# A change to a kernel

A Trainium2 kernel in raw Bass. Each change is traced through the code before it is run; then its result is given, and at the end why.

## The inputs

From the reference program:

~~~python
kernel_name = 'mk_gnn_resnorm_d2_gnn_r8_8b49ae'
~~~

The reference program's inputs, by name, type and shape:

~~~text
x: float32 [12500, 64]
src: int32 [400000]
dst: int32 [400000]
edge_attr_32: float32 [400000, 32]
L0_gnn_W1n: float32 [64, 128]
L0_gnn_b1n: float32 [128]
L0_gnn_W2n: float32 [128, 64]
L0_gnn_b2n: float32 [64]
L0_gnn_W1e: float32 [32, 64]
L0_gnn_b1e: float32 [64]
L0_gnn_W2e: float32 [64, 64]
L0_gnn_b2e: float32 [64]
L0_gnn_res_w: float32 [1]
L0_gnn_dp_scale: float32 [1]
L0_gnn_gamma: float32 [64]
L0_gnn_beta: float32 [64]
L1_gnn_W: float32 [64, 64]
L1_gnn_b: float32 [64]
~~~

## The kernel

This version passes the check below. Parts that the changes do not touch are left out, as marked.

~~~python
import concourse.bass as bass
from concourse import mybir
from contextlib import ExitStack
def gnn_two_layers(nc, x, src, dst, edge_attr, W1n, b1n, W2n, b2n, W1e, b1e, W2e, b2e,
                   res_w, dp_scale, gamma, beta, W, b, out):
    f32, i32, bf16 = mybir.dt.float32, mybir.dt.int32, mybir.dt.bfloat16
    ALU, ACT, AX = mybir.AluOpType, mybir.ActivationFunctionType, mybir.AxisListType
    P = 128
    N, D = x.shape
    E, DE = edge_attr.shape
    HN = W1n.shape[1]
    EPS = 1e-5
    SLOPE = 0.1
    K = 25
    GE = K * P
    G = E // GE
    assert G * GE == E and HN == P and D == 64 and DE == 32
    B = -(-N // P)
    NL = N - (B - 1) * P
    R = D + 2
    Q = 4
    S = -(-K // Q)
    W_OF = [min(Q, K - Q * s) for s in range(S)]
    BIAS = 2 * S
    BP = B
# ... lines 26 to 29 left out
    with ctx:
        def sb(name, shape, dt=f32):
            return ctx.enter_context(nc.sbuf_tensor(name, shape, dt))
        def sem(name):
            return ctx.enter_context(nc.semaphore(name))
        node_rows = nc.dram_tensor("node_rows", [BP * P, D], f32).ap()
        hop_rows = nc.dram_tensor("hop_rows", [BP * P, D], f32).ap()
# ... lines 37 to 48 stand in the diff
        ea = sb("ea", [P, 2, K, DE])
        eaT = sb("eaT", [P, 4, P])
        hb = sb("hb", [P, 4, 2 * P])
# ... lines 52 to 58 stand in the diff
        bucket = sb("bucket", [P, 2, K], i32)
# ... lines 60 to 65 stand in the diff
        upper = sb("upper", [P, P], bf16)
        upper_f = sb("upper_f", [P, P])
        counts_T = sb("counts_T", [P, P])
        ones_b = sb("ones_b", [P, P], bf16)
        zeros_b = sb("zeros_b", [1, 512], bf16)
# ... lines 71 to 92 left out
        dinv = sb("dinv", [P, BP])
        place = sb("place", [P, 2, B])
        thr = sb("thr", [P, 2])
        cmp_w = sb("cmp_w", [P, 2, B])
# ... lines 97 to 102 stand in the diff
        s_turn = {k: sem(f"{k}_turns") for k in ("sync", "gpsimd", "vector")}
        s_fill = sem("fills_landed")
# ... lines 105 to 120 left out
        s_n2 = sem("node_layer2_done")
        s_nc = sem("node_rows_copied")
# ... lines 123 to 129 stand in the diff
        s_eb = sem("edge_bias_done")
        s_lk = sem("edge_leaky_done")
        s_l2 = sem("edge_layer2_done")
        s_b3 = sem("edge_bias_parts_made")
        s_msg = sem("messages_made")
        s_bk = sem("bucket_ids_made")
        s_ob = sem("buckets_marked")
        s_hist = sem("buckets_counted")
        s_total = sem("bucket_totals_ready")
        s_rows = [[sem(f"rows_gathered{q}_{s}") for s in range(S)] for q in range(2)]
# ... lines 140 to 145 left out
        s_m4 = [sem(f"node_marks{i}") for i in range(S)]
        s_u4 = [sem(f"node_marks_used{i}") for i in range(S)]
        s_sel = sem("group_rows_selected")
# ... lines 149 to 151 left out
        s_pa = sem("ranks_ready")
# ... lines 153 to 155 left out
        s_pr = sem("positions_summed")
        s_pi = sem("positions_rounded")
# ... lines 158 to 168 stand in the diff
        s_h2 = sem("h2_made")
        s_hT = sem("h2_transposed")
        s_hTs = sem("h2_transpose_copied")
        s_lin = sem("last_product_done")
        s_res = sem("residual_added")
        s_fin = sem("output_made")
# ... lines 175 to 183 stand in the diff
            return g * S + s
        def through(n):
            return n + (1 + BIAS)
# ... lines 187 to 198 left out
        def tiles(s):
            return slice(Q * s, Q * s + W_OF[s])
        def over(e, count, body, apart=0):
# ... lines 202 to 206 left out
                body(i, i * 2 + 1, 1)
            if count % 2:
# ... lines 209 to 214 stand in the diff
            both = e.value_load(rng_d[0:1, which, bass.ds(g, 1)], min_val=0, max_val=257 * (B - 1))
            return (e.snap(both & 255, min_val=0, max_val=B - 1),
                    e.snap(both >> 8, min_val=0, max_val=B - 1))
        N_LOADS = 21
        src_flat = src_i[:, :, :].rearrange("p g k -> p (g k)")
        dst_flat = dst_i[:, :, :].rearrange("p g k -> p (g k)")
        H_flat = H_all[:, :, :].rearrange("p b f -> p (b f)")
        def src_cols(g):
            return src_flat[:, bass.ds(g * K, K)]
        def dst_cols(g):
            return dst_flat[:, bass.ds(g * K, K)]
# ... lines 226 to 286 stand in the diff
        @block.sync
        def _(e):
            e.dma_start(dst_g[0:G, :], dst.rearrange("(g e) -> g e", e=GE)).then_inc(s_dg, 16)
# ... lines 290 to 292 left out
            e.dma_start(X[0:NL, B - 1, :], x[(B - 1) * P:N, :]).then_inc(s_xld, 16)
            for i_sb, i_dr in ((src_i, src), (dst_i, dst)):
                e.dma_start(i_sb[:, :, :], i_dr.rearrange("(g p k) -> p g k", p=P, k=K)).then_inc(s_ids, 16)
            def spread_ranges(n):
# ... lines 297 to 300 left out
                e.dma_start(rng_d[0:1, n, 0:G], range_dram[n:n + 1, 0:G]).then_inc(s_rngld[n], 16)
# ... lines 302 to 314 left out
            def load_features(i, g, q):
                first = e.snap(g * GE)
# ... lines 317 to 320 left out
                e.wait_ge(s_msg, through(step(g - 2, S - 1)))
                e.sem_inc(s_turn["sync"], 1)
# ... lines 323 to 327 left out
            def load_dst_row(i, g, q):
                first = e.snap(g * GE)
                e.wait_ge(s_pi, g + 1)
                e.dma_start(dst_row[:, q, :], dst[bass.ds(first, GE)]
                            .rearrange("(a e) -> a e", a=1).to_broadcast([P, GE])).then_inc(s_row[q], 16)
            over_groups(e, load_dst_row)
            for q in range(2):
# ... lines 335 to 347 stand in the diff
            e.dma_start(out[(B - 1) * P:N, :], H[0:NL, B - 1, :]).then_inc(s_out, 16)
            e.wait_ge(s_out, 32)
        @block.gpsimd
        def _(e):
            e.memset(ident[:, :], 0.0).then_inc(s_fill, 1)
            e.memset(upper_f[:, :], 1.0).then_inc(s_fill, 1)
# ... lines 354 to 363 stand in the diff
            e.iota(thr[:, 0:1], [[0, 1]], base=0, channel_multiplier=GE, **lanes)
            e.iota(thr[:, 1:2], [[0, 1]], base=GE - 1, channel_multiplier=GE, **lanes)
            e.wait_ge(s_fill, 3)
            e.affine_select(out=ident[:, :], in_=ident[:, :], compare_op=ALU.not_equal, fill=1.0,
                            base=0, pattern=[[-1, P]], channel_multiplier=1)
            e.affine_select(out=upper[:, :], in_=ones_b[:, :], compare_op=ALU.is_gt, fill=0.0,
                            base=0, pattern=[[1, P]], channel_multiplier=-1)
            e.affine_select(out=upper_f[:, :], in_=upper_f[:, :], compare_op=ALU.is_gt, fill=0.0,
                            base=0, pattern=[[1, P]], channel_multiplier=-1).then_inc(s_const, 1)
            e.wait_ge(s_ids, 32)
            def gather_nodes(i, g, q):
                e.wait_ge(s_msg, through(step(g - 2, S - 1)))
                e.wait_ge(s_idx[q], (i + 1) * 16)
                e.wait_ge(s_nst, 16)
                e.sem_inc(s_turn["gpsimd"], 1)
                for k in range(K):
# ... lines 380 to 382 left out
                    ).then_inc(s_rows[q][k // Q], 16)
            over_groups(e, gather_nodes)
            def scatter_rows(i, g, q):
                e.wait_ge(s_rec, g + 2)
                e.wait_ge(s_pi, g + 3)
                e.sem_inc(s_turn["gpsimd"], 1)
                for k in range(K):
                    e.indirect_dma_start(
                        out=sorted_rows,
# ... lines 392 to 400 stand in the diff
                    e.indirect_dma_start(
                        out=rows[:, q, k, :], out_offset=None, in_=hop_rows,
                        in_offset=bass.IndirectOffsetOnAxis(ap=idx[:, q, k:k + 1], axis=0),
                    ).then_inc(s_rows6[q], 16)
            over_groups(e, gather_hop)
        @block.scalar
        def _(e):
# ... lines 408 to 435 left out
            e.sem_inc(s_eb, BIAS)
            def copy_transpose(g, s):
                w = W_OF[s] * DE
                e.wait_ge(s_tp, through(step(g, s)))
                e.wait_ge(s_l1, through(before4(g, s)))
                nc.scalar.activation(eaT[0:w, s % 4, :], bank[0][0:w, 0:P], ACT.Copy).then_inc(s_tc, 1)
            def add_bias(g, s):
                parts, cols = (P, 2 * P) if W_OF[s] == Q else (D, P)
                e.wait_ge(s_l1, through(step(g, s)))
                e.wait_ge(s_lk, through(before4(g, s)))
                nc.scalar.activation(hb[0:parts, s % 4, 0:cols], hidden(s)[0:parts, 0:cols],
                                     ACT.Identity, bias=b1e_c[0:parts, :]).then_inc(s_eb, 1)
            copy_transpose(0, 0)
            copy_transpose(0, 1)
# ... lines 450 to 462 stand in the diff
            for n in range(3):
                deviation(n)
            e.sem_inc(s_rec, 1)
            def rows_out(i, g, q):
                if not isinstance(i, int) or i > 0:
                    e.wait_ge(s_sc[q], i * (16 * K))
                nc.scalar.activation(msg[:, q, :, D:D + 1].bitcast(i32), src_cols(g).unsqueeze(2), ACT.Copy)
                nc.scalar.activation(msg[:, q, :, D + 1:R].bitcast(i32), dst_cols(g).unsqueeze(2), ACT.Copy)
                e.wait_ge(s_sel, g + 1)
                for c in range(4):
                    w = min(8, K - 8 * c)
                    last = nc.scalar.activation(
                        msg[:, q, 8 * c:8 * c + w, 0:D],
# ... lines 476 to 486 stand in the diff
                                            ACT.Copy)
            last.then_inc(s_wTs, 1)
            e.sem_inc(s_hTs, 2)
            def h2_copies(i, j, q):
                e.wait_ge(s_hT, pair_through(j))
                e.wait_ge(s_lin, pair_through(j - 2))
                nc.scalar.activation(eaT[:, q, :], bank[0][:, q * P:(q + 1) * P],
                                     ACT.Copy).then_inc(s_hTs, 1)
            over(e, NP, h2_copies)
# ... lines 496 to 508 stand in the diff
            e.wait_ge(s_const, 1)
            e.wait_ge(s_load, 16 * N_LOADS)
            def node_network(i, j, q):
                e.wait_ge(s_xr[q], (i + 1) * 16 if not (isinstance(j, int) and j == NP - 1) else (i + 2) * 16)
# ... lines 513 to 518 left out
                for h in range(2):
                    mm = nc.tensor.matmul(bank[1 + q][:, h * P:(h + 1) * P], w1n[:, h, :],
                                          eaT[:, q, :], start=True, stop=True)
                mm.then_inc(s_n1, 1)
                e.wait_ge(s_nl, pair_through(j))
                e.wait_ge(s_nc, pair_through(j - 2))
                for h in range(2):
                    o = bank[3 + q][:, h * D:(h + 1) * D]
                    nc.tensor.matmul(o, ones_f[:, :], b2n_r[:, :], start=True, stop=False)
                    mm = nc.tensor.matmul(o, hl[:, q, h * P:(h + 1) * P], w2n[:, :], start=False, stop=True)
# ... lines 529 to 535 stand in the diff
                e.wait_ge(s_tc, through(step(g, s) - 1))
                nc.tensor.transpose(bank[0][0:w, 0:P],
                                    ea[:, q, tiles(s), :].rearrange("p k f -> p (k f)"), ident[:, :])\
                    .then_inc(s_tp, 1)
            def layer1(g, s):
                e.wait_ge(s_tc, through(step(g, s)))
                e.wait_ge(s_eb, through(before(g, s)))
                o = hidden(s)
                if W_OF[s] == Q:
                    for h in range(2):
                        mm = nc.tensor.matmul(o[:, h * P:(h + 1) * P], w1e[:, h, :], eaT[:, s % 4, :],
                                              start=True, stop=True)
                else:
                    mm = nc.tensor.matmul(o[0:D, 0:P], w1e[0:DE, 0, 0:D], eaT[0:DE, s % 4, :],
                                          start=True, stop=True)
                mm.then_inc(s_l1, 1)
            def layer2(g, s):
# ... lines 553 to 558 left out
                if w == Q:
                    for h in range(2):
                        mm = nc.tensor.matmul(o[:, h * P:(h + 1) * P], hl[:, s % 4, h * P:(h + 1) * P],
                                              w2e[:, :, :].rearrange("p t f -> p (t f)"),
                                              start=False, stop=(h == 1))
                else:
                    mm = nc.tensor.matmul(o[:, 0:D], hl[0:D, s % 4, 0:P], w2e[0:D, 0, :],
# ... lines 566 to 574 left out
            def edge_network(i, g, q):
                for s in range(S):
# ... lines 577 to 583 left out
                    e.wait_ge(s_ob, through(step(g, s)))
                    for k in range(W_OF[s]):
# ... lines 586 to 593 stand in the diff
            nc.tensor.matmul(bank[4][:, 0:B], counts_T[0:B, :], upper_f[0:B, 0:B], start=True, stop=True)\
                .then_inc(s_bases, 1)
            e.wait_ge(s_g1, 1)
            def select_rows(i, g, q):
# ... lines 598 to 601 left out
                with e.Fori(lo, hi + 1) as blk:
                    n = e.snap(seen4)
                    blk = a_block(blk)
# ... lines 605 to 613 stand in the diff
                    mm = nc.tensor.matmul(bank[c][:, :], ones_b[0:1, :], zeros_b[:, :], start=False, stop=True)
                mm.then_inc(s_sel, 1)
                for s in range(S):
                    w = W_OF[s]
                    rank = bank[4 + s % 2][:, 0:(Q + 1) * B].rearrange("p (k b) -> p k b", b=B)
                    e.wait_ge(s_ob4, through(step(g, s)))
                    e.wait_ge(s_pl, through(before(g, s)))
                    nc.tensor.matmul(rank[:, 0:w + 1, :], ones_b[0:1, :], zeros_b[:, 0:(w + 1) * B],
                                     start=True, stop=False)
                    for k in range(w):
# ... lines 624 to 626 left out
                        mm = nc.tensor.matmul(rank[:, k + 1:w + 1, :], ones_b[:, :],
                                              ob[:, s % 3, k:k + 1, :].to_broadcast([P, n, B]),
                                              start=False, stop=(k == w - 1))
# ... lines 630 to 646 stand in the diff
            e.wait_ge(s_wTs, 1)
            def last_product(i, j, q):
                e.wait_ge(s_h2, pair_through(j))
                e.wait_ge(s_hTs, pair_through(j - 2))
                nc.tensor.transpose(bank[0][:, q * P:(q + 1) * P],
                                    hb[:, q, 0:P], ident[:, :]).then_inc(s_hT, 1)
                e.wait_ge(s_hTs, pair_through(j))
                e.wait_ge(s_res, pair_through(j - 2))
                for h in range(2):
                    o = bank[1 + q][:, h * D:(h + 1) * D]
                    nc.tensor.matmul(o, ones_f[:, :], b_r[:, :], start=True, stop=False)
                    mm = nc.tensor.matmul(o, eaT[:, q, :], wT[:, h, :],
                                          start=False, stop=True)
                mm.then_inc(s_lin, 1)
            over(e, NP, last_product)
        @block.vector
        def _(e):
            done = [0]
            def link(ins):
# ... lines 666 to 678 stand in the diff
                    op0=ALU.mult, op1=ALU.add))
                nc.vector.tensor_copy(rng_i[0:G, 0:1], rng_f[0:G, 0:1]).then_inc(s_rngd, 1)
            for s_of, n in ((s_nl, 2), (s_nc, 2), (s_lk, BIAS), (s_msg, BIAS), (s_ob, BIAS), (s_ob4, BIAS),
# ... lines 682 to 689 stand in the diff
            nc.vector.memset(wT[:, :, :], 0.0)
            nc.vector.memset(X[:, B - 1, :], 0.0)
            nc.vector.memset(ea[:, :, :, :], 0.0).then_inc(s_wzero, 1)
            e.wait_ge(s_dg, 16)
            link(nc.vector.tensor_reduce(rng_f[0:G, 0:1], dst_g[0:G, :], AX.X, ALU.min))
            link(nc.vector.tensor_reduce(rng_f[0:G, 1:2], dst_g[0:G, :], AX.X, ALU.max))
# ... lines 696 to 701 stand in the diff
                e.wait_ge(s_n2, pair_through(j - 2))
                nc.vector.scalar_tensor_tensor(out=hl[:, q, :], in0=hb[:, q, :], scalar=SLOPE,
                                               in1=hb[:, q, :], op0=ALU.mult, op1=ALU.max).then_inc(s_nl, 1)
# ... lines 705 to 728 left out
            def leaky(g, s):
                parts, cols = (P, 2 * P) if W_OF[s] == Q else (D, P)
                e.wait_ge(s_eb, through(step(g, s)))
                e.wait_ge(s_l2, through(before4(g, s)))
                nc.vector.scalar_tensor_tensor(
                    out=hl[0:parts, s % 4, 0:cols], in0=hb[0:parts, s % 4, 0:cols], scalar=SLOPE,
                    in1=hb[0:parts, s % 4, 0:cols], op0=ALU.mult, op1=ALU.max).then_inc(s_lk, 1)
            leaky(0, 0)
            def messages(i, g, q):
                def message(s):
                    w = W_OF[s]
                    e.wait_ge(s_l2, through(step(g, s)))
                    e.wait_ge(s_rows[q][s], (i + 1) * (16 * w))
                    nc.vector.tensor_tensor(msg[:, q, tiles(s), 0:D],
                                            edge_out(s)[:, 0:w * D].rearrange("p (k f) -> p k f", f=D),
                                            rows[:, q, tiles(s), :], ALU.mult).then_inc(s_msg, 1)
# ... lines 745 to 750 stand in the diff
                    e.wait_ge(s_hist, through(before(g, s)))
                    mark_buckets(s, q, s_ob)
# ... lines 753 to 762 stand in the diff
            def norm(t, to, squares, n):
                link(nc.vector.tensor_reduce(mean[:, :], t, AX.X, ALU.add))
# ... lines 765 to 782 left out
            norm(U[:, :, :], U[:, :, :], H[:, :, :], 1)
            link(nc.vector.tensor_tensor(U[:, :, :], U[:, :, :], gam[:, :].unsqueeze(1).to_broadcast(wide), ALU.mult))
# ... lines 785 to 792 stand in the diff
            link(nc.vector.tensor_copy(place[:, 0, :], bank[4][:, 0:B]))
# ... lines 794 to 798 left out
            e.sem_inc(s_g1, 1)
            def marks_and_places(i, g, q):
                e.wait_ge(s_row[q], (i + 1) * 16)
                by_tile = dst_row[:, q, :].rearrange("p (e k) -> p k e", k=K)
                lo, hi = block_range(e, g, 0)
                with e.Fori(lo, hi + 1) as blk:
                    n = e.snap(seen4)
# ... lines 806 to 812 stand in the diff
                nc.vector.tensor_scalar(bucket[:, q, :], src_cols(g), 7, None,
                                        ALU.arith_shift_right).then_inc(s_bk4, 1)
                e.wait_ge(s_bk4, g + 1)
                e.wait_ge(s_pr, through(step(g, 0) - 1))
                mark_buckets(0, q, s_ob4, 3)
                def add_places(s):
# ... lines 819 to 821 left out
                    e.wait_ge(s_pa, through(step(g, s)))
                    e.wait_ge(s_run, through(step(g, s) - 1))
                    e.wait_ge(s_pl, through(step(g, s) - 1))
                    nc.vector.tensor_tensor(after, now, rank[:, w, :], ALU.add).then_inc(s_run, 1)
                    e.wait_ge(s_pr, through(step(g, s) - 3))
# ... lines 827 to 837 left out
                for s in range(S + 2):
                    if s < S:
                        add_places(s)
                    if s + 1 < S:
                        if s + 1 >= 3:
                            e.wait_ge(s_pm, through(step(g, s + 1) - 3))
# ... lines 844 to 848 left out
                e.wait_ge(s_pr, through(step(g, S - 1)))
# ... lines 850 to 855 stand in the diff
                nc.vector.tensor_copy(src_cols(g).unsqueeze(2), msg[:, q, :, D:D + 1].bitcast(i32))
# ... lines 857 to 875 stand in the diff
                h2 = hb[:, q, 0:P].rearrange("p (b f) -> p b f", f=D)
                e.wait_ge(s_hT, pair_through(j - 2))
                nc.vector.tensor_tensor(h2, H[:, pair, :], U[:, pair, :], ALU.add).then_inc(s_ha, 1)
                e.wait_ge(s_ha, j + 1)
                nc.vector.tensor_tensor(h2, h2, dinv[:, pair].unsqueeze(2).to_broadcast([P, 2, D]),
                                        ALU.mult).then_inc(s_h2, 1)
                e.wait_ge(s_lin, pair_through(j))
# ... lines 883 to 888 left out
            e.sem_inc(s_fin, 1)
# ... lines 890 to 906 left out
~~~

## The check

Each version is built for the chip and then run in the instruction-level simulator with its race detector on. The run must end, and the outputs must be finite and agree with the reference within bounds. A version can fail by a data race, a semaphore race, a deadlock, NaN or inf, wrong values, a read of memory that it has not written, or a refusal by the build. The simulator fills memory that was never written with NaN and refuses most reads of bytes that still belong to an earlier tile.

## Change 1, to the kernel above

~~~diff
--- before.py
+++ after.py
@@ -37,12 +37,13 @@
         sorted_rows = nc.dram_tensor("sorted_rows", [E, R], f32).ap()
         range_dram = nc.dram_tensor("range_dram", [2, P], i32).ap()
         X = sb("X", [P, BP, D])
+        PARTS_W = 2 * K * 3 * R // 2
         TAB_W = max((B + 1) * (D + 1), 2 * GE)
-        tab = sb("tab", [P, TAB_W])
+        tab = sb("tab", [P, max(TAB_W, PARTS_W)])
         agg0 = tab[:, 0:B * (D + 1)].rearrange("p (b f) -> p b f", f=D + 1)
         dst_row = tab[:, 0:2 * GE].bitcast(i32).rearrange("p (q e) -> p q e", q=2)
         U = sb("U", [P, BP, D])
-        H_all = sb("H", [P, B + 1, D])
+        H_all = sb("H", [P, max(B + 1, -(-PARTS_W // D)), D])
         H = H_all[:, 0:B, :]
         src_i = sb("src_i", [P, G, K], i32)
         dst_i = sb("dst_i", [P, G, K], i32)
@@ -52,7 +53,7 @@
         hl = sb("hl", [P, 4, 2 * P])
         rows = sb("rows", [P, 2, K, D])
         msg = sb("msg", [P, 2, K, R])
-        OH = sb("OH", [P, K, P])
+        OH = sb("OH", [P, K, 2 * P], bf16)
         ob = sb("ob", [P, 3, Q, B], bf16)
         rank_w = sb("rank_w", [P, 3, Q, B])
         idx = sb("idx", [P, 2, K], i32)
@@ -60,6 +61,8 @@
         pos_f = sb("pos_f", [P, 2, K])
         pos_i = sb("pos_i", [P, 2, K], i32)
         iota_n = sb("iota_n", [P, P])
+        iota_2 = sb("iota_2", [P, 2 * P], bf16)
+        local = sb("local", [P, 2, K])
         block0 = sb("block0", [P, B + 1])
         node_id = sb("node_id", [P, BP])
         ident = sb("ident", [P, P])
@@ -97,6 +100,15 @@
         rng_f = sb("rng_f", [P, 2])
         rng_i = sb("rng_i", [P, 2], i32)
         dst_g = OH[:, :, :].rearrange("p k e -> p (k e)").bitcast(i32)
+        OH4 = OH[:, :, 0:P]
+        parts_2 = H_all[:, :, :].rearrange("p b f -> p (b f)")[:, 0:PARTS_W].bitcast(bf16)\
+            .rearrange("p (q k t f) -> p q k t f", q=2, k=K, t=3)
+        parts_56 = tab[:, 0:PARTS_W].bitcast(bf16).rearrange("p (q k t f) -> p q k t f", q=2, k=K, t=3)
+        g1_hi = rows[:, :, :, :].rearrange("p q k f -> p (q k f)")[:, 0:B * D // 2].bitcast(bf16)\
+            .rearrange("p (b f) -> p b f", f=D)
+        g1_low = H_all[:, :, :].rearrange("p b f -> p (b f)")[:, 0:B * D].bitcast(bf16)\
+            .rearrange("p (t b f) -> p t b f", t=2, f=D)
+        g1_parts = [g1_hi, g1_low[:, 0], g1_low[:, 1]]
         rng_d = sb("rng_d", [1, 2, P], i32)
         bank = [ctx.enter_context(nc.psum_tensor(f"bank{i}", [P, 512], f32)) for i in range(6)]
         sums = ctx.enter_context(nc.psum_tensor("sums", [P, 2, 512], f32))
@@ -123,7 +135,7 @@
         s_nst = sem("node_rows_stored")
         s_ea = [sem(f"edge_features_in{q}") for q in range(2)]
         s_idx = [sem(f"src_indices_in{q}") for q in range(2)]
-        s_ix6 = sem("dst_indices_copied")
+        s_ix6 = [sem(f"dst_indices_in{q}") for q in range(2)]
         s_tp = sem("edge_transposed")
         s_tc = sem("edge_transpose_copied")
         s_l1 = sem("edge_layer1_done")
@@ -158,11 +170,10 @@
         s_sc = [sem(f"rows_scattered{q}") for q in range(2)]
         s_m = [sem(f"sorted_rows_in{q}") for q in range(2)]
         s_srt = sem("sorted_ids_kept")
-        s_free5 = sem("stage5_group_summed")
+        s_zero = sem("sums_zeroed")
         s_g2 = sem("hop_rows_made")
         s_g2st = sem("hop_rows_stored")
         s_rows6 = [sem(f"hop_rows_gathered{q}") for q in range(2)]
-        s_free6 = sem("stage6_group_summed")
         s_wT = sem("W_transposed")
         s_wTs = sem("W_transpose_copied")
         s_ha = sem("hop_sum_with_loop")
@@ -175,9 +186,16 @@
         s_out = sem("output_stored")
         class Visits:
             def __init__(self, tag):
-                self.marks = [sem(f"{tag}_marks{s}") for s in range(S)]
-                self.used = [sem(f"{tag}_used{s}") for s in range(S)]
-                self.added = sem(f"{tag}_added")
+                self.high = sem(f"{tag}_high_parts_made")
+                self.rest1 = sem(f"{tag}_first_rest_made")
+                self.mid = sem(f"{tag}_middle_parts_made")
+                self.rest2 = sem(f"{tag}_second_rest_made")
+                self.low = sem(f"{tag}_low_parts_made")
+                self.done = sem(f"{tag}_group_summed")
+        s_local = sem("visit_local_ids_made")
+        s_marks = [sem(f"visit_marks{s}") for s in range(S)]
+        s_used = [sem(f"visit_marks_used{s}") for s in range(S)]
+        s_added = sem("visit_added")
         v2, v5, v6 = Visits("dst"), Visits("src1"), Visits("src2")
         block = ctx.enter_context(nc.Block())
         def step(g, s):
@@ -209,6 +227,8 @@
                 body(count // 2, count - 1, 0)
         def over_groups(e, body, apart=0):
             over(e, G, body, apart)
+        def group_before(i, g, q):
+            return None if isinstance(g, int) and g == 0 else (g - 1, 1 - q)
         def pair_through(j):
             return j + 3
         def block_range(e, g, which):
@@ -226,61 +246,93 @@
         def a_block(value):
             return nc.s_assert_within(value, 0, B - 1, skip_runtime_bounds_check_because=
                                       "the ranges hold block numbers of the nodes of edges")
+        def make_high(e, v, g, q, data, parts, signal=True):
+            i = nc.scalar.activation(parts, data, ACT.Copy)
+            if signal:
+                i.then_inc(v.high, 1)
+        def make_rest1(e, v, g, data, parts):
+            e.wait_ge(v.high, g + 3)
+            nc.vector.tensor_tensor(data, data, parts[:, :, 0, 0:D], ALU.subtract).then_inc(v.rest1, 1)
+        def make_mid(e, v, g, data, parts):
+            e.wait_ge(v.rest1, g + 1)
+            nc.scalar.activation(parts[:, :, 1, 0:D], data, ACT.Copy).then_inc(v.mid, 1)
+        def make_rest2(e, v, g, data, parts):
+            e.wait_ge(v.mid, g + 1)
+            nc.vector.tensor_tensor(data, data, parts[:, :, 1, 0:D], ALU.subtract).then_inc(v.rest2, 1)
+        def make_low(e, v, g, data, parts):
+            e.wait_ge(v.rest2, g + 1)
+            nc.scalar.activation(parts[:, :, 2, 0:D], data, ACT.Copy).then_inc(v.low, 1)
         def mark_and_add(e, v, regs, g, q, which, ids, table, width):
             seen, last_blk, last_row = regs
             lo, hi = block_range(e, g, which)
             with e.Fori(lo, hi + 1, 2) as blk:
                 n = e.snap(seen)
                 blk = a_block(blk)
-                for half in range(2):
-                    for s in range(S):
-                        w = W_OF[s]
-                        e.wait_ge(v.used[s], n * 2 + (half + 1))
-                        nc.vector.scalar_tensor_tensor(
-                            out=OH[:, tiles(s), :],
-                            in0=ids[:, bass.ds(g * K + Q * s, w)].unsqueeze(2).to_broadcast([P, w, P]),
-                            scalar=block0[:, bass.ds(blk + half, 1)],
-                            in1=iota_n[:, :].unsqueeze(1).to_broadcast([P, w, P]),
-                            op0=ALU.subtract, op1=ALU.is_equal).then_inc(v.marks[s], 1)
-                    if half == 0:
-                        add_last(e, v, n, last_blk, last_row, table, width)
+                e.wait_ge(s_marks[S - 1], n + 1)
+                nc.vector.tensor_scalar(local[:, q, :], ids[:, bass.ds(g * K, K)],
+                                        block0[:, bass.ds(blk, 1)], None, ALU.subtract)\
+                    .then_inc(s_local, 1)
+                add_last(e, v, n, last_blk, last_row, table, width)
+                e.wait_ge(s_local, n + 1)
+                for s in range(S):
+                    e.wait_ge(s_used[s], n + 1)
+                    for k in range(Q * s, Q * s + W_OF[s]):
+                        i = nc.vector.tensor_scalar(OH[:, k, :], iota_2[:, :], local[:, q, k:k + 1],
+                                                    None, ALU.is_equal)
+                    i.then_inc(s_marks[s], 1)
                 e.reg_mov(last_row, q)
                 e.reg_mov(last_blk, blk)
                 e.reg_add(seen, seen, 1)
         def add_last(e, v, n, last_blk, last_row, table, width):
             first = e.snap(last_blk, min_val=0, max_val=B - 1) * width
             row = sums[:, bass.ds(e.snap(last_row, min_val=0, max_val=1), 1), 0:2 * width]
-            e.wait_ge(v.used[S - 1], n * 2 + 1)
-            e.wait_ge(v.added, n + 1)
+            e.wait_ge(s_used[S - 1], n + 1)
+            e.wait_ge(s_added, n + 1)
             part = table[:, bass.ds(first, 2 * width)]
             nc.vector.tensor_tensor(part, part, row.rearrange("p a f -> p (a f)"), ALU.add)\
-                .then_inc(v.added, 1)
-        def sum_by_node(e, v, regs, g, q, which, data):
+                .then_inc(s_added, 1)
+        def sum_by_node(e, v, regs, g, q, which, parts, width):
             seen, free = regs
             lo, hi = block_range(e, g, which)
-            width = data.shape[2]
             e.reg_add(free, seen, 1)
+            e.wait_ge(v.low, g + 3)
             with e.Fori(lo, hi + 1, 2):
                 n = e.snap(seen)
-                e.wait_ge(v.added, e.snap(free))
-                for half in range(2):
-                    for s in range(S):
-                        e.wait_ge(v.marks[s], n * 2 + (half + 1))
-                        for k in range(Q * s, Q * s + W_OF[s]):
-                            mm = nc.tensor.matmul(sums[:, q, half * width:(half + 1) * width],
-                                                  OH[:, k, :], data[:, k, :],
-                                                  start=(k == 0), stop=(k == K - 1))
-                        mm.then_inc(v.used[s], 1)
+                e.wait_ge(s_added, e.snap(free))
+                nc.tensor.matmul(sums[:, q, 0:2 * width], ones_b[0:1, :], zeros_b[:, 0:2 * width],
+                                 start=True, stop=False)
+                for s in range(S):
+                    e.wait_ge(s_marks[s], n + 2)
+                    for k in range(Q * s, Q * s + W_OF[s]):
+                        for half in range(2):
+                            for t in range(3):
+                                w = width if t == 0 else D
+                                mm = nc.tensor.matmul(sums[:, q, half * width:half * width + w],
+                                                      OH[:, k, half * P:(half + 1) * P],
+                                                      parts[:, k, t, 0:w], start=False, stop=False)
+                    if s == S - 1:
+                        mm = nc.tensor.matmul(sums[:, q, 0:2 * width], ones_b[0:1, :],
+                                              zeros_b[:, 0:2 * width], start=False, stop=True)
+                    mm.then_inc(s_used[s], 1)
                 e.reg_add(seen, seen, 1)
                 e.reg_add(free, seen, 2)
-        def group_summed(signal):
-            nc.tensor.matmul(bank[5][0:1, 0:1], ones_b[0:1, 0:1], zeros_b[:, 0:1], start=True, stop=True)\
-                .then_inc(signal, 1)
-        def open_sums(e, v, width):
+            nc.tensor.matmul(bank[5][0:1, 0:1] if v is not v2 else bank[0][0:1, 0:1], ones_b[0:1, 0:1],
+                             zeros_b[:, 0:1], start=True, stop=True).then_inc(v.done, 1)
+        def first_row(e, regs):
+            e.reg_mov(regs[1], 0)
+            e.reg_mov(regs[2], 1)
+        def open_visits(e, regs):
+            for counter in (s_local, *s_marks):
+                e.sem_inc(counter, 1)
+            e.reg_add(regs[0], regs[0], 1)
+            first_row(e, regs)
+        def open_sums(e, regs, width):
             for s in range(S - 1):
-                e.sem_inc(v.used[s], 1)
+                e.sem_inc(s_used[s], 1)
             nc.tensor.matmul(sums[:, 1, 0:2 * width], ones_b[0:1, :], zeros_b[:, 0:2 * width],
-                             start=True, stop=True).then_inc(v.used[S - 1], 1)
+                             start=True, stop=True).then_inc(s_used[S - 1], 1)
+            if regs is not None:
+                e.reg_add(regs[0], regs[0], 1)
         def row_of(v, n):
             return v.rearrange("(a n) -> a n", a=1) if n is None else \
                 v.rearrange("(a n) -> a n", a=1).to_broadcast([n, v.shape[0]])
@@ -335,13 +387,18 @@
                 e.wait_ge(s_sc[q], 16 * K * ((G + 1 - q) // 2))
             def load_sorted(i, g, q):
                 first = e.snap(g * GE)
-                e.wait_ge(s_free5, g + 1)
+                e.wait_ge(v5.low, g + 1)
                 e.dma_start(msg[:, q, :, :],
                             sorted_rows[bass.ds(first, GE), :].rearrange("(p k) f -> p k f", k=K))\
                     .then_inc(s_m[q], 16)
             over_groups(e, load_sorted)
             e.wait_ge(s_g2, 1)
             e.dma_start(hop_rows.rearrange("(b p) f -> p b f", p=P), U[:, :, :]).then_inc(s_g2st, 16)
+            def load_indices(i, g, q):
+                first = e.snap(g * K)
+                e.wait_ge(v6.high, g + 1)
+                e.dma_start(idx[:, q, :], dst_flat[:, bass.ds(first, K)]).then_inc(s_ix6[q], 16)
+            over_groups(e, load_indices)
             e.wait_ge(s_fin, 1)
             e.dma_start(out[0:(B - 1) * P, :].rearrange("(b p) f -> p b f", p=P), H[:, 0:B - 1, :])\
                 .then_inc(s_out, 16)
@@ -354,10 +411,9 @@
             e.memset(ones_b[:, :], 1.0).then_inc(s_fill, 1)
             e.memset(zeros_b[:, :], 0.0)
             e.memset(ones_f[:, :], 1.0)
-            for q in range(2):
-                e.memset(msg[:, q, :, :], 1.0)
             small = dict(channel_multiplier=0, allow_small_or_imprecise_dtypes=True)
             e.iota(iota_n[:, :], [[1, P]], base=0, **small)
+            e.iota(iota_2[:, :], [[1, 2 * P]], base=0, **small)
             e.iota(block0[:, :], [[P, B + 1]], base=0, **small)
             lanes = dict(allow_small_or_imprecise_dtypes=True)
             e.iota(node_id[:, :], [[P, B]], base=0, channel_multiplier=1, **lanes)
@@ -392,9 +448,10 @@
                         out_offset=bass.IndirectOffsetOnAxis(ap=pos_i[:, q, k:k + 1], axis=0),
                         in_=msg[:, q, k, :], in_offset=None).then_inc(s_sc[q], 16)
             over_groups(e, scatter_rows)
+            e.wait_ge(s_g2st, 16)
             def gather_hop(i, g, q):
-                e.wait_ge(s_free6, g + 1)
-                e.wait_ge(s_ix6, g + 1)
+                e.wait_ge(v6.low, g + 1)
+                e.wait_ge(s_ix6[q], (i + 1) * 16)
                 e.wait_ge(s_g2st, 16)
                 e.sem_inc(s_turn["gpsimd"], 1)
                 for k in range(K):
@@ -450,13 +507,28 @@
             add_bias(0, 0)
             copy_transpose(0, 2)
             add_bias(0, 1)
+            def high_of_step(g, q, s):
+                e.wait_ge(s_msg, through(step(g, s)))
+                make_high(e, v2, g, q, msg[:, q, tiles(s), 0:D], parts_2[:, q, tiles(s), 0, 0:D],
+                          signal=(s == S - 1))
+            e.sem_inc(v2.high, 2)
+            e.sem_inc(v2.low, 2)
             def edge_copies(i, g, q):
                 for s in range(S):
                     if (t := ahead(g, q, s + 3)) is not None:
                         copy_transpose(t[0], t[2])
                     if (t := ahead(g, q, s + 2)) is not None:
                         add_bias(t[0], t[2])
-            over_groups(e, edge_copies)
+                    if s == 1:
+                        e.wait_ge(v2.done, g + 1)
+                    if s > 0:
+                        high_of_step(g, q, s - 1)
+                    if s == 3 and (t := group_before(i, g, q)) is not None:
+                        make_low(e, v2, t[0], msg[:, t[1], :, 0:D], parts_2[:, t[1]])
+                high_of_step(g, q, S - 1)
+                make_mid(e, v2, g, msg[:, q, :, 0:D], parts_2[:, q])
+            over_groups(e, edge_copies, apart=1)
+            make_low(e, v2, G - 1, msg[:, 0, :, 0:D], parts_2[:, 0])
             def deviation(n):
                 e.wait_ge(s_var, n + 1)
                 nc.scalar.activation(std[:, :], var[:, :], ACT.Sqrt).then_inc(s_dev, 1)
@@ -476,11 +548,18 @@
                         bank[c][:, 0:w * D].rearrange("p (k f) -> p k f", f=D), ACT.Copy)
                 last.then_inc(s_rec, 1)
             over_groups(e, rows_out, apart=1)
-            def copy_indices(i, g, q):
-                e.wait_ge(s_free6, g + 1)
-                nc.scalar.activation(idx[:, q, :], dst_cols(g), ACT.Copy).then_inc(s_ix6, 1)
-            e.wait_ge(s_srt, G)
-            over_groups(e, copy_indices)
+            def split(v, arrived, data):
+                def split_group(i, g, q):
+                    e.wait_ge(v.done, g + 1)
+                    arrived(i, q)
+                    make_high(e, v, g, q, data(q), parts_56[:, q, :, 0, 0:D])
+                    make_mid(e, v, g, data(q), parts_56[:, q])
+                    make_low(e, v, g, data(q), parts_56[:, q])
+                e.sem_inc(v.high, 2)
+                e.sem_inc(v.low, 2)
+                over_groups(e, split_group)
+            split(v5, lambda i, q: e.wait_ge(s_m[q], (i + 1) * 16), lambda q: msg[:, q, :, 0:D])
+            split(v6, lambda i, q: e.wait_ge(s_rows6[q], (i + 1) * (16 * K)), lambda q: rows[:, q, :, :])
             e.wait_ge(s_wT, 1)
             for h in range(2):
                 last = nc.scalar.activation(wT[h * D:(h + 1) * D, h, :], bank[3][h * D:(h + 1) * D, 0:D],
@@ -496,13 +575,12 @@
             deviation(3)
         @block.tensor
         def _(e):
-            regs2, regs5, regs6 = ([e.alloc_register(f"pe_{name}{n}") for name in ("seen", "free")]
-                                   for n in (2, 5, 6))
+            regs = [e.alloc_register(f"pe_{name}") for name in ("seen", "free")]
             seen4 = e.alloc_register("pe_seen4")
-            for r in (regs2[0], regs5[0], regs6[0], seen4):
+            for r in (regs[0], seen4):
                 e.reg_mov(r, 0)
             for s_of, n in ((s_xT, 2), (s_n1, 2), (s_n2, 2), (s_tp, BIAS), (s_l1, BIAS), (s_l2, BIAS),
-                            (s_hist, BIAS), (s_pa, BIAS), (s_free5, 2), (s_free6, 2), (s_hT, 2), (s_lin, 2)):
+                            (s_hist, BIAS), (s_pa, BIAS), (v2.done, 2), (v5.done, 2), (v6.done, 2), (s_hT, 2), (s_lin, 2)):
                 e.sem_inc(s_of, n)
             for s in range(S):
                 e.sem_inc(s_u4[s], 1)
@@ -529,7 +607,7 @@
                 mm.then_inc(s_n2, 1)
             over(e, NP, node_network)
             e.wait_ge(s_rngld[0], 16)
-            open_sums(e, v2, D + 1)
+            open_sums(e, None, D + 1)
             nc.tensor.matmul(bank[5][0:B, 0:1], ones_b[0:1, 0:B], zeros_b[:, 0:1], start=True, stop=False)
             def transpose(g, q, s):
                 w = W_OF[s] * DE
@@ -586,8 +664,10 @@
                         mm = nc.tensor.matmul(bank[5][0:B, 0:1], ob[:, s % 2, k, :], ones_b[:, 0:1],
                                               start=False, stop=False)
                     mm.then_inc(s_hist, 1)
-                sum_by_node(e, v2, regs2, g, q, 0, msg[:, q, :, 0:D + 1])
-            over_groups(e, edge_network)
+                if (t := group_before(i, g, q)) is not None:
+                    sum_by_node(e, v2, regs, *t, 0, parts_2[:, t[1]], D + 1)
+            over_groups(e, edge_network, apart=1)
+            sum_by_node(e, v2, regs, G - 1, 0, 0, parts_2[:, 0], D + 1)
             nc.tensor.matmul(bank[5][0:B, 0:1], ones_b[0:1, 0:B], zeros_b[:, 0:1], start=False, stop=True)\
                 .then_inc(s_total, 1)
             e.wait_ge(s_cT, 1)
@@ -605,9 +685,10 @@
                     for s in range(S):
                         e.wait_ge(s_m4[s], n + 1)
                         for k in range(Q * s, Q * s + W_OF[s]):
-                            mm = nc.tensor.matmul(bank[k // 8][:, (k % 8) * D:(k % 8 + 1) * D], OH[:, k, :],
-                                                  U[:, bass.ds(blk, 1), :].rearrange("p a f -> p (a f)"),
-                                                  start=False, stop=False)
+                            for part in g1_parts:
+                                mm = nc.tensor.matmul(bank[k // 8][:, (k % 8) * D:(k % 8 + 1) * D], OH4[:, k, :],
+                                                      part[:, bass.ds(blk, 1), :].rearrange("p a f -> p (a f)"),
+                                                      start=False, stop=False)
                         mm.then_inc(s_u4[s], 1)
                     e.reg_add(seen4, seen4, 1)
                 for c in range(4):
@@ -630,17 +711,14 @@
                     mm.then_inc(s_pa, 1)
             over_groups(e, select_rows)
             e.wait_ge(s_rngld[1], 16)
-            open_sums(e, v5, D)
+            open_sums(e, regs, D)
             def sum_sorted(i, g, q):
-                sum_by_node(e, v5, regs5, g, q, 1, msg[:, q, :, 0:D])
-                group_summed(s_free5)
+                sum_by_node(e, v5, regs, g, q, 1, parts_56[:, q], D)
             over_groups(e, sum_sorted)
             e.wait_ge(s_g2, 1)
-            open_sums(e, v6, D)
+            open_sums(e, regs, D)
             def sum_hop(i, g, q):
-                e.wait_ge(s_rows6[q], (i + 1) * (16 * K))
-                sum_by_node(e, v6, regs6, g, q, 1, rows[:, q, :, :])
-                group_summed(s_free6)
+                sum_by_node(e, v6, regs, g, q, 1, parts_56[:, q], D)
             over_groups(e, sum_hop)
             nc.tensor.transpose(bank[3][:, 0:D], w_sb[:, :, :].rearrange("p a f -> p (a f)"),
                                 ident[0:D, 0:D]).then_inc(s_wT, 1)
@@ -666,13 +744,11 @@
                 done[0] += 1
                 ins.then_inc(s_dv, 1)
                 e.wait_ge(s_dv, done[0])
-            regs2, regs5, regs6 = ([e.alloc_register(f"dve_{name}{n}") for name in ("seen", "blk", "row")]
-                                   for n in (2, 5, 6))
+            regs = [e.alloc_register(f"dve_{name}") for name in ("seen", "blk", "row")]
             seen4 = e.alloc_register("dve_seen4")
-            for r in (*regs2[:2], *regs5[:2], *regs6[:2], seen4):
-                e.reg_mov(r, 0)
-            for r in (regs2[2], regs5[2], regs6[2]):
-                e.reg_mov(r, 1)
+            e.reg_mov(regs[0], 0)
+            e.reg_mov(seen4, 0)
+            first_row(e, regs)
             def pack_ranges(low_high):
                 link(nc.vector.scalar_tensor_tensor(
                     out=rng_f[0:G, 0:1], in0=low_high[0:G, 1:2], scalar=256.0, in1=low_high[0:G, 0:1],
@@ -682,8 +758,8 @@
                             (s_pl, BIAS), (s_run, BIAS), (s_pm, BIAS), (s_pr, BIAS), (s_pi, 2),
                             (s_h2, 2), (s_res, 2)):
                 e.sem_inc(s_of, n)
-            for v in (v2, v5, v6):
-                e.sem_inc(v.added, 1)
+            for counter in (s_added, *s_marks):
+                e.sem_inc(counter, 1)
             nc.vector.memset(w1e[:, :, :], 0.0)
             nc.vector.memset(w2e[:, :, :], 0.0)
             nc.vector.memset(w1n[:, :, :], 0.0)
@@ -696,6 +772,7 @@
             link(nc.vector.tensor_copy(rng_i[0:G, :], rng_f[0:G, :]))
             link(nc.vector.tensor_scalar(rng_i[0:G, :], rng_i[0:G, :], 7, None, ALU.arith_shift_right))
             pack_ranges(rng_i)
+            nc.vector.memset(parts_2[:, :, :, 0, D:R], 1.0)
             link(nc.vector.memset(tab[:, :], 0.0))
             def node_values(i, j, q):
                 e.wait_ge(s_nb, pair_through(j))
@@ -745,6 +822,7 @@
                 nc.vector.tensor_scalar(bucket[:, q, :], src_cols(g), 7, None,
                                         ALU.arith_shift_right).then_inc(s_bk, 1)
                 e.wait_ge(s_bk, g + 1)
+                e.wait_ge(v2.low, g + 1)
                 for s in range(S):
                     if (t := ahead(g, q, s + 1)) is not None:
                         leaky(t[0], t[2])
@@ -753,10 +831,14 @@
                     if s > 0:
                         message(s - 1)
                 message(S - 1)
-                mark_and_add(e, v2, regs2, g, q, 0, dst_flat, tab, D + 1)
-            over_groups(e, messages)
-            add_last(e, v2, e.snap(regs2[0]), regs2[1], regs2[2], tab, D + 1)
-            e.wait_ge(v2.added, e.snap(regs2[0]) + 2)
+                make_rest1(e, v2, g, msg[:, q, :, 0:D], parts_2[:, q])
+                if (t := group_before(i, g, q)) is not None:
+                    mark_and_add(e, v2, regs, *t, 0, dst_flat, tab, D + 1)
+                make_rest2(e, v2, g, msg[:, q, :, 0:D], parts_2[:, q])
+            over_groups(e, messages, apart=1)
+            mark_and_add(e, v2, regs, G - 1, 0, 0, dst_flat, tab, D + 1)
+            add_last(e, v2, e.snap(regs[0]), regs[1], regs[2], tab, D + 1)
+            e.wait_ge(s_added, e.snap(regs[0]) + 2)
             wide = [P, B, D]
             def spread(t):
                 return t.unsqueeze(2).to_broadcast(wide)
@@ -785,8 +867,13 @@
             link(nc.vector.tensor_tensor(U[:, :, :], U[:, :, :], bet[:, :].unsqueeze(1).to_broadcast(wide), ALU.add))
             link(nc.vector.tensor_tensor(U[:, :, :], U[:, :, :], X[:, :, :], ALU.add))
             norm(U[:, :, :], X[:, :, :], H[:, :, :], 2)
-            nc.vector.tensor_tensor(U[:, :, :], X[:, :, :], spread(dinv[:, :]), ALU.mult)
-            nc.vector.memset(H_all[:, :, :], 0.0)
+            link(nc.vector.tensor_tensor(U[:, :, :], X[:, :, :], spread(dinv[:, :]), ALU.mult))
+            rest = tab[:, 0:B * D].rearrange("p (b f) -> p b f", f=D)
+            link(nc.vector.tensor_copy(g1_parts[0], U[:, :, :]))
+            link(nc.vector.tensor_tensor(rest, U[:, :, :], g1_parts[0], ALU.subtract))
+            link(nc.vector.tensor_copy(g1_parts[1], rest))
+            link(nc.vector.tensor_tensor(rest, rest, g1_parts[1], ALU.subtract))
+            link(nc.vector.tensor_copy(g1_parts[2], rest))
             e.wait_ge(s_total, 1)
             nc.vector.tensor_copy(counts_T[0:B, :], bank[5][0:B, 0:1].to_broadcast([B, P])).then_inc(s_cT, 1)
             e.wait_ge(s_bases, 1)
@@ -806,7 +893,7 @@
                     blk = a_block(blk)
                     for s in range(S):
                         e.wait_ge(s_u4[s], n + 1)
-                        nc.vector.tensor_scalar(OH[:, tiles(s), :], by_tile[:, tiles(s), :],
+                        nc.vector.tensor_scalar(OH4[:, tiles(s), :], by_tile[:, tiles(s), :],
                                                 node_id[:, bass.ds(blk, 1)], None,
                                                 ALU.is_equal).then_inc(s_m4[s], 1)
                     e.reg_add(seen4, seen4, 1)
@@ -850,6 +937,10 @@
                 e.wait_ge(s_rec, g + 2)
                 nc.vector.tensor_copy(pos_i[:, q, :], pos_f[:, q, :]).then_inc(s_pi, 1)
             over_groups(e, marks_and_places)
+            e.wait_ge(s_sel, G)
+            nc.vector.memset(H_all[:, :, :], 0.0).then_inc(s_zero, 1)
+            e.wait_ge(s_zero, 1)
+            open_visits(e, regs)
             e.wait_ge(s_rngld[1], 16)
             def keep_and_mark(i, g, q):
                 e.wait_ge(s_m[q], (i + 1) * 16)
@@ -857,19 +948,29 @@
                 nc.vector.tensor_copy(dst_cols(g).unsqueeze(2), msg[:, q, :, D + 1:R].bitcast(i32))\
                     .then_inc(s_srt, 1)
                 e.wait_ge(s_srt, g + 1)
-                mark_and_add(e, v5, regs5, g, q, 1, src_flat, H_flat, D)
-            over_groups(e, keep_and_mark)
-            add_last(e, v5, e.snap(regs5[0]), regs5[1], regs5[2], H_flat, D)
-            e.wait_ge(v5.added, e.snap(regs5[0]) + 2)
+                make_rest1(e, v5, g, msg[:, q, :, 0:D], parts_56[:, q])
+                if (t := group_before(i, g, q)) is not None:
+                    mark_and_add(e, v5, regs, *t, 1, src_flat, H_flat, D)
+                make_rest2(e, v5, g, msg[:, q, :, 0:D], parts_56[:, q])
+            over_groups(e, keep_and_mark, apart=1)
+            mark_and_add(e, v5, regs, G - 1, 0, 1, src_flat, H_flat, D)
+            add_last(e, v5, e.snap(regs[0]), regs[1], regs[2], H_flat, D)
+            e.wait_ge(s_added, e.snap(regs[0]) + 2)
             link(nc.vector.tensor_tensor(H[:, :, :], H[:, :, :], U[:, :, :], ALU.add))
             link(nc.vector.tensor_tensor(H[:, :, :], H[:, :, :], spread(dinv[:, :]), ALU.mult))
             link(nc.vector.tensor_tensor(U[:, :, :], H[:, :, :], spread(dinv[:, :]), ALU.mult))
             nc.vector.memset(H_all[:, :, :], 0.0).then_inc(s_g2, 1)
+            e.wait_ge(s_g2, 1)
+            open_visits(e, regs)
             def mark_hop(i, g, q):
-                mark_and_add(e, v6, regs6, g, q, 1, src_flat, H_flat, D)
-            over_groups(e, mark_hop)
-            add_last(e, v6, e.snap(regs6[0]), regs6[1], regs6[2], H_flat, D)
-            e.wait_ge(v6.added, e.snap(regs6[0]) + 2)
+                make_rest1(e, v6, g, rows[:, q, :, :], parts_56[:, q])
+                if (t := group_before(i, g, q)) is not None:
+                    mark_and_add(e, v6, regs, *t, 1, src_flat, H_flat, D)
+                make_rest2(e, v6, g, rows[:, q, :, :], parts_56[:, q])
+            over_groups(e, mark_hop, apart=1)
+            mark_and_add(e, v6, regs, G - 1, 0, 1, src_flat, H_flat, D)
+            add_last(e, v6, e.snap(regs[0]), regs[1], regs[2], H_flat, D)
+            e.wait_ge(s_added, e.snap(regs[0]) + 2)
             e.sem_inc(s_turn["vector"], 1)
             def h2_and_residual(i, j, q):
                 pair = bass.ds(j * 2, 2)
~~~

### Trace

1. Hunks in order.
- Sizes: PARTS_W = 2·25·3·66/2 = 4950 words. `tab` and `H` are now sized to at least that.
- OH becomes bf16 [P,25,256]. `iota_2` (bf16) and `local` are new.
- Views: OH4, parts_2 (in H), parts_56 (in tab), g1_hi (in rows), g1_low (in H).
- Semaphores: s_ix6 becomes a pair, s_zero is new, and Visits gets high/rest1/mid/rest2/low/done. Shared s_local, s_marks, s_used and s_added replace the per-stage ones.
- Helpers: group_before, the make_* splits, new mark_and_add, sum_by_node, open_visits and open_sums.
- sync: load_sorted waits v5.low; load_indices is new.
- gpsimd: the msg memset goes, iota_2 comes, gather_hop gets new waits.
- scalar: splitting is woven into stage 2, and `split` serves stages 5 and 6.
- tensor: summing is one group late, with three g1 parts.
- vector: one register set, late marks, g1 parts, H zeroed later.

2. Views and space. OH takes 25·256·2 = 12800 bytes, as 25·128·4 did. dst_g then has 3200 int32 = GE. parts_2 and parts_56 need 4950 words: tab has at least 6400, and H at least 78·64 = 4992. g1_hi needs B·32 words of the 3200 in rows. The rank view puts 5B floats in one bank, so B ≤ 102. That alone allows 101 and 102, but with x of 12500 rows B is 98; the growth is small. No concrete overflow appears.

3. Operands. Matmuls pair bf16 OH with bf16 parts, so types agree. iota_2 holds 0..255, exact in bf16. `local` is an fp32 [P,1] scalar per k, and the Trainium skill (VectorE scalar operands) lets such a scalar keep its own dtype beside a stream of another. sums takes 2·65 = 130 columns, inside a bank. Three bf16 parts carry about 24 bits, so values stay close to fp32.

4. Are the shared counts right? Stage 2, n=0: s_marks=1 meets `n + 1`; the local write makes s_local=1 and meets `n + 1`. s_used[S-1]=1 from open_sums and s_added=1 let the dummy add run, giving s_added=2. Marks reach 2, and PE's `s_marks[s], n + 2` passes. After T visits: s_local=T, s_marks=T+1, s_used=T+1, s_added=T+1. The last add gives T+2, which `regs[0] + 2` expects.

5. Reopening. open_visits makes seen T+1, s_local T+1, s_marks T+2; open_sums makes s_used T+2 and PE's seen T+1. With n=T+1: marks need T+2, used T+2, added T+2; all hold. local reaches T+2 = n+1. PE waits marks T+3, met after this visit. Stage 6 repeats this. DVE has passed s_zero or s_g2 before its sequencer increment, so no engine increment is pending there.

6. Row reuse. Visit m is added when s_added=m+3. A group's first visit n waits n+1, so n-2 is added; n-1 is in the other row. Later visits wait seen+2, so the previous visit is added. PE and DVE are therefore never in one bank of sums at the same time. The `last_row` reset to 1 meets the zeroed row 1.

7. Does stage 2 deadlock? For group g, ACT at s==1 waits done ≥ g+1, which is done(g-2) with bias 2. PE issues that at the end of edge_network(g-1). It needs marks(g-2), made in messages(g-1) after rest1(g-1), which needs high(g-1), already issued. DVE waits v2.low ≥ g+1, that is low(g-2), issued in edge_copies(g-1) at s==3. That needs rest2(g-2), the end of messages(g-2). low(g-1) at s==3 of g needs rest2(g-1), behind mid(g-1), which ACT issued before group g. High(s-1) waits for message(s-1) only after copies s+3 and biases s+2 have been issued. No cycle shows. For g=0 and 1 the biases answer. The tail handles G-1 with q=0, which needs G odd; the pair loop with `ahead` and the separate last body point to it, though the `ahead` lines are left out.

8. Buffers of stage 2. high(g) overwrites parts_2[q] after done(g-2). rest1 changes msg after v2.high reaches g+3; mid waits rest1, rest2 waits mid, low waits rest2. messages(g) overwrites msg[q] after low(g-2). PE waits v.low ≥ g+3, exactly low(g). The count column is filled by `memset(parts_2[:, :, :, 0, D:R], 1.0)`, and parts writes stop at D. msg columns D:R are no longer filled early, yet stage 2 reads only 0:D, and rows_out fills them before the scatter.

9. The done matmul of v2 writes bank[0][0:1,0:1]. Could ACT still be reading a transpose there? The latest one issued by edge_network(g) is (g+1,2). PE is past s_marks for group g-1. DVE made those marks after `v.high, g + 3` in make_rest1(g), and ACT signalled that high after copy_transpose(g+1,2) at s=6. The Trainium skill (PSUM) calls the ScalarE queue strict FIFO, so that copy precedes. lo ≤ hi gives at least one visit. The read is finished, and there is no bank conflict. At G-1 no transposes remain. bank[5] keeps the histogram open, untouched.

10. g1 parts. norm is over H and linked, so H is free; rows were consumed by the messages. Every copy and subtraction is linked before `sem_inc(s_g1, 1)`, and PE waits s_g1. H is cleared only after `wait_ge(s_sel, G)`; s_sel rises once per group without bias, so all reads of the parts are done.

11. `rest` writes tab[0:B·D]. dst_row lies in the same bytes, and its first load shows only `s_pi, g + 1`, already met by the bias of 2. The wait that keeps the load behind agg0 must lie in the left-out sync lines. If it opened before s_g1, the load could race `rest`; the printed lines do not decide it. This stays the open risk.

12. Stage 5. load_sorted(g) follows low(g-2), which also follows DVE's id copies of g-2 through rest2. ACT's first write of parts_56 follows s_m. That follows all scatters, hence all positions and all dst_row reads. high(g) needs done(g-2), whose marks are in keep_and_mark(g-1); sum(g-1) needs low(g-1), whose rest2 ends that same body; low(g) then follows rest2(g). It advances to G-1. bank[5] is written by done only after DVE marks of stage 5, so the rank reads are over. Stage 4's OH4 reads are over through s_sel.

13. Stage 6. idx[q] is reloaded after high(g-2), which waited for the rows of g-2, so the gather has read its indices. rows[q] is gathered after low(g-2). s_ix6[q] counts 16 per trip with i+1. sync passes s_g2 first, so dst_flat is final, as s_srt's removed wait once assured. The counter chain is that of stage 5. hop_rows are read after s_g2st.

14. Weighing. No certain fault was found in the counts, splits or reused banks. The riskiest printed access is bank[0] in v2's done matmul, closed by `e.wait_ge(v.high, g + 3)` ahead of the marks. The only possible fault is a data race on tab under a hidden wait. The forecast is a pass, with that race as the main alternative.

Verdict before the run: it passes the check (chance of passing: 77 in 100).

### Result

The version passed the check.

## Why change 1 passed

A near version failed with a data race:

~~~text
RaceCondition: Single-core race (core 0)
WRITE(local) without proper synchronization with prior op READ(local) which is DVE instruction #4864, but this WRITE is only synchronized with DVE instructions through #4862.
Prior Instruction I-5974 : DVE TensorScalarPtr wait:S[visit_marks_used0]>=R[DVE_tmp_5955] out=[dt.bfloat16@OH_set:[[6400, 128], [1, 256]]] in=[dt.bfloat16@iota_2_set:[[256, 128], [1, 256]], dt.float32@local_set:[[50, 128], [1, 1]]] op0=AluOpType.is_equal reverse0=False op1=AluOpType.bypass reverse1=False apply_transpose=False is_tensor_scalar_addr=False is_scalar_tensor_tensor=False is_tensor_tensor_scan=False negate_second_output=False 
[cut]
~~~

From that version to this one:

~~~diff
--- before.py
+++ after.py
@@ -269,4 +269,5 @@
                 n = e.snap(seen)
                 blk = a_block(blk)
+                e.wait_ge(s_marks[S - 1], n + 1)
                 nc.vector.tensor_scalar(local[:, q, :], ids[:, bass.ds(g * K, K)],
                                         block0[:, bass.ds(blk, 1)], None, ALU.subtract)\
@@ -302,5 +303,5 @@
                                  start=True, stop=False)
                 for s in range(S):
-                    e.wait_ge(s_marks[s], n + 1)
+                    e.wait_ge(s_marks[s], n + 2)
                     for k in range(Q * s, Q * s + W_OF[s]):
                         for half in range(2):
@@ -758,5 +759,6 @@
                             (s_h2, 2), (s_res, 2)):
                 e.sem_inc(s_of, n)
-            e.sem_inc(s_added, 1)
+            for counter in (s_added, *s_marks):
+                e.sem_inc(counter, 1)
             nc.vector.memset(w1e[:, :, :], 0.0)
             nc.vector.memset(w2e[:, :, :], 0.0)
~~~

The easiest place to break is `local[:, q, :]`. Every visit of a group rewrites the same 25 scalars, and the previous visit's `tensor_scalar(OH[:, k, :], iota_2[:, :], local[:, q, k:k + 1], ...)` reads them on the same engine. `add_last` and its `s_used` and `s_added` waits stand after the rewrite, so they cannot cover it. `e.wait_ge(s_marks[S - 1], n + 1)` does: with the opening 1, n finished visits make n+1, and the last mark follows all earlier ones on that engine.

The near version lacked this wait. Its message names a mark, DVE #4864, reading `local_set`, and a later write synchronized only through #4862. The writer is not printed; it is likely the next visit's `local` subtraction.

The other two edits fit the count. The opening 1 lets visit 0 pass, and the tensor side moves to `n + 2`, since visit n's marks now bring the count there. `open_visits` adds 1 to marks and to the register, so the equality survives each stage.

The deciding rule comes from the message: for two compute instructions on DVE, engine order alone does not order a write after an earlier read. The Trainium skill (VectorE) warns of same-engine read-after-write; harm on a chip was not run.

The trace in hindsight. The forecast was right. Steps 4 to 6 decided it: their recounted values for marks, used, added and reopening agree with the code. The main risk was nevertheless not argued: step 4 checks that `s_marks=1 meets` the wait but never says that it guards `local` against the previous visit's reads, and step 14 ranks `bank[0]` as riskiest instead. Step 9's latest transpose and step 11 rest on left-out lines. The pass settles step 11's doubt for the simulator, which reported no race on `tab`; it settles nothing about the chip.

To carry over. When a loop gains a small scratch tile that is rewritten each trip and read by later instructions of the same engine, find the wait before the rewrite that covers the last reader of the previous trip, then recount its opening value and every other wait on that semaphore.
